# A change to a kernel

A Trainium2 kernel in raw Bass. Each change is traced through the code before it is run; then its result is given, and at the end why.

## The inputs

From the reference program:

~~~python
kernel_name = 'mk_decoder_preln_d1_seqx_r4_f0c4bc'
~~~

The reference program's inputs, by name, type and shape:

~~~text
x: float32 [16, 256, 512]
ctx_2048: float32 [16, 256, 512]
L0_attn_wq: float32 [512, 512]
L0_attn_wk: float32 [512, 128]
L0_attn_wv: float32 [512, 128]
L0_attn_wo: float32 [512, 512]
L0_xattn_theta_w: float32 [128, 256]
L0_xattn_theta_b: float32 [128]
L0_xattn_phi_w: float32 [128, 256]
L0_xattn_phi_b: float32 [128]
L0_xattn_g_w: float32 [128, 256]
L0_xattn_g_b: float32 [128]
L0_xattn_ln_gamma: float32 [128, 512]
L0_xattn_ln_beta: float32 [128, 512]
L0_xattn_out_w: float32 [256, 128]
L0_xattn_out_b: float32 [256]
L0_ffn_Wg: float32 [512, 8]
L0_ffn_w1: float32 [8, 512, 2048]
L0_ffn_w2: float32 [8, 2048, 512]
~~~

## The kernel

This version passes the check below. Parts that the changes do not touch are left out, as marked.

~~~python
from contextlib import ExitStack
import concourse.bass as bass
from concourse import mybir
F32 = mybir.dt.float32
F32R = mybir.dt.float32r
BF16 = mybir.dt.bfloat16
I32 = mybir.dt.int32
ALU = mybir.AluOpType
ACT = mybir.ActivationFunctionType
AX = mybir.AxisListType
P = 128
B, S, D = 16, 256, 512
NT = B * S // P
TPB = S // P
KD = D // P
H, G, HD = 32, 8, 16
REP = H // G
KVW = G * HD
QKV = D + 2 * KVW
LAT = 128
E, FF, TOPK = 8, 2048, 2
CAP = (5 * B * S * TOPK) // (4 * E)
NF = FF // P
SLOTS = E * CAP
BLK = CAP // 2
BT = BLK // P
# ... lines 27 to 32 stand in the diff
    if not (isinstance(value, int) and value <= 0):
        eng.wait_ge(sem, ONE + value)
def wait_apart(eng, sem, value, passed, start=ONE):
    if not (isinstance(value, int) and value <= 0):
        eng.wait_ge(sem, start + value).then_inc(passed, 1)
def f32(ap):
    return ap.bitcast(F32)
class Scope:
    def __init__(self, nc):
        self.nc = nc
        self.ctx = ExitStack()
        self.sems, self.zero_sems = [], []
    def __enter__(self):
        self.ctx.__enter__()
        return self
    def __exit__(self, *a):
        self.ctx.__exit__(*a)
        if self.sems:
            self.nc.clear_and_free_semaphores(self.sems + self.zero_sems)
            self.nc.all_engine_barrier()
    def sb(self, name, shape, dt=F32):
        return self.ctx.enter_context(self.nc.sbuf_tensor(name, shape, dt))
    def ps(self, name, shape, dt=F32):
        return self.ctx.enter_context(self.nc.psum_tensor(name, shape, dt))
    def sem(self, name):
        self.sems.append(self.nc.alloc_semaphore(name))
        return self.sems[-1]
    def zero_sem(self, name):
        self.zero_sems.append(self.nc.alloc_semaphore(name))
        return self.zero_sems[-1]
    def credit(self):
        engines = (self.nc.gpsimd, self.nc.scalar, self.nc.vector, self.nc.sync)
        for i, sem in enumerate(self.sems):
            engines[i % len(engines)].sem_inc(sem, ONE)
        self.nc.all_engine_barrier()
# ... lines 68 to 71 left out
def stage_constants(nc, io, t):
    with Scope(nc) as s:
        raw = {n: s.sb(f"raw_{n}", list(t[n][0].shape)) for n in t["split"]}
        ident_set, mask_set = s.sem("ident_zeroed"), s.sem("mask_zeroed")
# ... lines 76 to 80 left out
        names = list(t["split"])
        def parts(n, out, x):
            if n != "wqkv":
                return [(out[:], x[:])]
            pairs = [(out[:, k, 0:D].rearrange("p (h g d) -> p g h d", h=REP, g=G),
                      x[:, k, 0:D].rearrange("p (g h d) -> p g h d", h=REP, g=G)) for k in range(KD)]
            return pairs + [(out[:, :, D:], x[:, :, D:])]
        @block.sync
        def _(sp):
            for n in names:
                sp.dma_start(raw[n][:], io[n]).then_inc(raw_loaded[n], 16)
            for c in range(CH):
                sp.dma_start(t["x"][:, c, :], io["x_tiles"][c]).then_inc(tables_loaded, 16)
            sp.dma_start(t["cos"][:], io["cos"]).then_inc(tables_loaded, 16)
            sp.dma_start(t["sin"][:], io["sin"]).then_inc(tables_loaded, 16)
            for n in ("theta_b", "phi_b", "g_b"):
                sp.dma_start(t[n][:], io[n].rearrange("(p o) -> p o", o=1)).then_inc(tables_loaded, 16)
            sp.dma_start(t["out_b"][:], io["out_b"]).then_inc(tables_loaded, 16)
            for n in t["whole"]:
                sp.dma_start(t[n][:], io[n]).then_inc(tables_loaded, 16)
            sp.dma_start(t["gamma"][:], io["gamma"]).then_inc(tables_loaded, 16)
            sp.dma_start(t["beta"][:], io["beta"]).then_inc(tables_loaded, 16)
            sp.wait_ge(tables_loaded, ONE + 16 * (8 + CH + len(t["whole"])))
        @block.gpsimd
        def _(pool):
            pool.memset(t["ident"][:], 0.0).then_inc(ident_set, 1)
            pool.memset(t["identb"][:], 0.0).then_inc(ident_set, 1)
            pool.memset(t["mask"][:], 0.0).then_inc(mask_set, 1)
            pool.memset(t["ones"][:], 1.0)
            pool.memset(t["upper"][:], 1.0).then_inc(mask_set, 1)
            pool.memset(t["avg"][:], 1.0 / P)
            pool.memset(t["half"][:], -0.5)
            pool.memset(t["eps"][:], EPS)
            pool.wait_ge(ident_set, ONE + 2)
            for m in (t["ident"], t["identb"]):
# ... lines 116 to 122 stand in the diff
        @block.scalar
        def _(act):
            for n in names:
                act.wait_ge(raw_loaded[n], ONE + 16)
                for out, x in parts(n, t[n][0], raw[n]):
                    m = act.activation(out, x, ACT.Copy)
                m.then_inc(hi_done, 1)
        @block.vector
        def _(dve):
            for i, n in enumerate(names):
                dve.wait_ge(raw_loaded[n], ONE + 16)
                dve.wait_ge(hi_done, ONE + i + 1)
                for (out, x), (hi, _) in zip(parts(n, t[n][1], raw[n]), parts(n, t[n][0], raw[n])):
                    m = dve.tensor_tensor(out, x, f32(hi), ALU.subtract)
                m.then_inc(lo_done, 1)
def stage_qkv(nc, io, t):
    with Scope(nc) as s:
        x = t["x"]
        xn = s.sb("qkv_xn", [P, CH, D])
        xh = [s.sb(f"qkv_xh{c}", [P, KD, P], F32R) for c in range(CH)]
        xl = [s.sb(f"qkv_xl{c}", [P, KD, P], F32R) for c in range(CH)]
        st6 = s.sb("qkv_st6", [P, CH, 6])
        mv = s.sb("qkv_mv", [P, CH, 2])
        ve = s.sb("qkv_ve", [P, CH])
        rstd = s.sb("qkv_rstd", [P, CH])
        rc = s.sb("qkv_rc", [P, 2, D + KVW])
        rs = s.sb("qkv_rs", [P, 2, D + KVW])
        xT = [s.ps(f"qkv_xT{c}", [P, D]) for c in range(2)]
        proj = [s.ps(f"qkv_proj{c}", [P, 1024]) for c in range(2)]
        x_loaded = [s.sem(f"x_loaded{c}") for c in range(CH)]
        stats, moments, eps_added, rstd_ready = (s.sem(n) for n in ("stats", "moments", "eps_added", "rstd_ready"))
        xn_ready, xT_ready, xh_ready, xl_ready = (s.sem(n) for n in ("xn_ready", "xT_ready", "xh_ready", "xl_ready"))
        proj_ready, rot_cos, rot_sin, rot_done, v_done = (
            s.sem(n) for n in ("proj_ready", "rot_cos", "rot_sin", "rot_done", "v_done"))
        passed_pool, passed_dve = s.sem("qkv_passed_pool"), s.sem("qkv_passed_dve")
# ... lines 158 to 177 left out
        def _(pool):
            def rstd_of(n, c):
                pool.wait_ge(moments, ONE + n + 1)
                pool.tensor_tensor(ve[:, c:c + 1], mv[:, c, 1:2], t["eps"][:], ALU.add).then_inc(eps_added, 1)
# ... lines 182 to 187 left out
            def turn(j, split_next, norm_next):
                for c in range(CH):
# ... lines 190 to 192 left out
                    pool.tensor_tensor(t["act"][:, n, :], rc[:, c % 2, 0:D], rs[:, c % 2, 0:D],
                                       ALU.add).then_inc(rot_done, 1)
                    pool.tensor_tensor(t["k"][:, n, :], rc[:, c % 2, D:], rs[:, c % 2, D:],
                                       ALU.add).then_inc(rot_done, 1)
# ... lines 197 to 219 left out
        def _(dve):
            def statistics(j, c):
# ... lines 222 to 224 left out
                wait_apart(dve, stats, n + 1, passed_dve)
# ... lines 226 to 246 left out
            def turn(j, split_next, norm_next):
                for c in range(CH):
# ... lines 249 to 252 left out
                    cos = t["cos"][:, c % TPB, :].unsqueeze(1).to_broadcast([P, H + G, HD])
# ... lines 254 to 256 left out
                    for half in range(2):
                        a, b = half * HD // 2, (1 - half) * HD // 2
                        sin = t["sin"][:, c % TPB, a:a + HD // 2].unsqueeze(1).to_broadcast([P, H + G, HD // 2])
# ... lines 260 to 271 left out
        def _(pe):
            def transposes(n, c):
                pe.wait_ge(xn_ready, ONE + n + 1)
                wait(pe, xl_ready, n - 1)
                for k in range(KD):
                    m = pe.transpose(xT[c % 2][:, k * P:(k + 1) * P], xn[:, c, k * P:(k + 1) * P], t["ident"][:])
                m.then_inc(xT_ready, 1)
            def first():
                for c in range(CH):
                    transposes(c, c)
            def turn(j, split_next, norm_next):
                for c in range(CH):
                    n = CH * j + c
                    pe.wait_ge(xl_ready, ONE + n + 1)
                    wait(pe, v_done, n - 1)
                    for half in range(2):
                        a, b = half * 512, min(QKV, half * 512 + 512)
                        for k in range(KD):
                            m = split_passes(pe, proj[c % 2][:, a:b], (xh[c][:, k, :], xl[c][:, k, :]),
                                             [w[:, k, a:b] for w in t["wqkv"]], k == 0, k == KD - 1)
                    m.then_inc(proj_ready, 1)
                    if split_next:
                        transposes(n + CH, c)
            turns(pe, first, turn)
def stage_attention(nc, io, t):
    HALVES = 2 * B
    UN = 4
    PIECES = 12
    with Scope(nc) as s:
        qst = [s.sb(f"at_qst{i}", [P, TPB, REP, UN, 64], F32R) for i in range(2)]
        kst = s.sb("at_kst", [P, TPB, G, 64], F32R)
        qs = [s.sb(f"at_qs{i}", [P, 2, REP, S], F32R) for i in range(4)]
        ks = [s.sb(f"at_ks{i}", [P, 2, S], F32R) for i in range(4)]
        nb = [s.sb(f"at_nb{i}", [P, 2, 2, REP, TPB]) for i in range(2)]
        mT = [s.sb(f"at_mT{i}", [32, P], F32R) for i in range(2)]
        pT = [s.sb(f"at_pT{i}", [P, REP, P]) for i in range(8)]
        vc = [s.sb(f"at_vc{i}", [P, TPB, G, 32]) for i in range(2)]
        raw = [s.sb(f"at_raw{i}", [P, TPB, D]) for i in range(2)]
        den = s.sb("at_den", [P, 64])
        rec = s.sb("at_rec", [P, 64])
        recb = s.sb("at_recb", [P, TPB, D])
        st = [s.ps(f"at_st{i}", [P, REP, P]) for i in range(3)]
        ring = [s.ps(f"at_ring{i}", [P, D]) for i in range(4)]
        pv = s.ps("at_pv", [P, D])
        o_den, o_rec = io["o_den"], io["o_rec"]
        names = ("q_hi", "q_stacked", "q_turned", "q_act", "q_dve", "k_turned", "k_kept", "m_turned", "m_kept", "k_hi",
                 "k_stacked", "scores", "maxima", "shifted", "probs", "masked", "v_ready", "sums",
                 "sums_kept", "den_loaded", "den_turned", "rec_stored", "recb_loaded", "attn_done", "filled")
        sm = {n: s.sem("at_" + n) for n in names}
        m_loaded = [s.sem(f"at_m_loaded{i}") for i in range(4)]
        raw_moved = [s.sem(f"at_raw_moved{i}") for i in range(2)]
        passed_pool, passed_dve, passed_sp = (s.sem("at_passed_" + n) for n in ("pool", "dve", "sp"))
        wo = [x[:].rearrange("p u h g c -> p (u h g c)").rearrange("p (k n) -> p k n", n=D) for x in qst]
        left = t["k"][:].rearrange("p a c -> p (a c)").rearrange("p (k n) -> p k n", n=D)
        wo_raw, x_in = left[:, 0:KD, :], [left[:, KD + c, :] for c in range(CH)]
        ah, al = ([qs[i][:, c // 2, 2 * (c % 2):2 * (c % 2) + 2, :].rearrange("p h n -> p (h n)")
                   .rearrange("p (k n) -> p k n", n=P) for c in range(CH)] for i in range(2))
        y = ring
        st6 = s.sb("op_st6", [P, CH, 6])
        mv = s.sb("op_mv", [P, CH, 2])
        ve = s.sb("op_ve", [P, NT])
        op = {n: s.sem("op_" + n) for n in ("wo_loaded", "wo_hi", "wo_lo", "hi", "lo", "y_ready", "x1_done", "stats",
                                            "moments", "eps", "kept", "rstd_ready", "passed_pool", "passed_dve")}
        x_loaded = [s.sem(f"op_x_loaded{c}") for c in range(CH)]
        rounds = NT // CH
        s.credit()
        block = s.ctx.enter_context(nc.Block())
        BLOCKS = ((0, 0), (0, 1), (1, 1))
        TURNS = ("s0", "s1", "m", "qa", "s2", "s3", "s4", "s5", "qb", "qc", "s6", "s7", "s8", "s9", "qd", "k", "s10", "s11")
        QUERIES = {"qa": (0, 0), "qb": (0, 2), "qc": (1, 0), "qd": (1, 2)}
        def bank(e, name):
            return ring[(2 * e + TURNS.index(name)) % 4]
        def within(x, low, high):
            return not isinstance(x, int) or low <= x < high
        def steps(eng, first, step):
            first()
# ... lines 348 to 358 left out
        def _(sp):
            def step(j, w, q, e):
# ... lines 361 to 370 left out
                if within(h - 1, 0, HALVES):
                    wait_apart(sp, sm["m_kept"], h, passed_sp)
                    i = (2 * q + e - 1) % 4
                    for r in range(2):
                        sp.dma_start(f32(qs[i][64 * r + 48:64 * r + 49, :, :, :]).rearrange("p g h n -> p (g h n)"),
                                     f32(mT[i % 2][16 * r:16 * r + 16, :])).then_inc(m_loaded[i], 16)
                if e == 0 and within(j - 3, 0, B):
# ... lines 378 to 380 left out
                    sp.dma_start(recb[:].rearrange("p u n -> p (u n)"),
                                 o_rec.unsqueeze(1).to_broadcast([G, HD, TPB * D])).then_inc(sm["recb_loaded"], 16)
# ... lines 383 to 391 left out
                if isinstance(h, int) and HALVES - 3 <= h < HALVES + 1:
                    sp.wait_ge(sm["k_stacked"], ONE + B)
                    rows = io["wo"].rearrange("(a h d) c n -> c a d h n", h=REP, d=HD)[h - HALVES + 3]
                    for a in range(2):
                        g = 2 * (h - HALVES + 3) + a
                        sp.dma_start(wo_raw[HD * g:HD * g + HD, :, :], rows[a]).then_inc(op["wo_loaded"], 16)
# ... lines 398 to 408 left out
        def _(pool):
            def mask(h, set_slot):
                for u in range(UN):
                    wait_apart(pool, sm["probs"], h + u + 1, passed_pool)
                    x = pT[4 * set_slot + u]
                    pool.affine_select(out=x[:], in_=x[:], compare_op=ALU.is_ge, fill=0.0, base=0,
                                       pattern=[[0, REP], [1, P]], channel_multiplier=-1).then_inc(sm["masked"], 1)
# ... lines 416 to 423 left out
            def stack_q(h, e, b):
                wait_apart(pool, sm["q_turned"], 4 * h - 4, passed_pool)
                q = t["act"][:, bass.ds(TPB * b, TPB), :].rearrange("p u (h g d) -> p (u h) g d", h=REP, g=G)
# ... lines 427 to 437 left out
            def step(j, w, q, e):
                h = 2 * j + e
                live = within(h - 2, 0, HALVES)
                if live:
                    mask(PIECES * (h - 2), (3 * e) % 2)
# ... lines 443 to 459 left out
                if live:
                    mask(PIECES * (h - 2) + 8, (3 * e + 2) % 2)
            steps(pool, first, step)
            with pool.Fori(0, rounds) as j:
                wait_apart(pool, op["kept"], j + 1, op["passed_pool"])
                now = ve[:, bass.ds(CH * j, CH)]
                pool.tensor_tensor(now, t["mv1"][:, bass.ds(CH * j, CH), 1], t["eps"][:].to_broadcast([P, CH]),
                                   ALU.add).then_inc(op["eps"], 1)
                wait_apart(pool, op["eps"], j + 1, op["passed_pool"])
                pool.tensor_tensor(t["rstd1"][:, bass.ds(CH * j, CH), 0], now, t["half"][:].to_broadcast([P, CH]),
                                   ALU.pow).then_inc(op["rstd_ready"], 1)
        @block.scalar
        def _(act):
            def keep_q(h, i, name, x, n):
                act.wait_ge(sm["q_turned"], ONE + 4 * h + 1 + sorted(QUERIES).index(name))
                gh, c = QUERIES[name]
                act.activation(qs[i][:, gh, c:c + 2, :].rearrange("p h n -> p (h n)"), x[:], ACT.Copy,
                               scale=HD ** -0.5).then_inc(sm["q_act"], 1)
            def keep_sums(h, qb, i, b):
                act.wait_ge(sm["sums"], ONE + 3 * h + (1 if qb == 0 else 3))
                if qb == 0:
                    wait(act, raw_moved[i], 80 * b)
                act.activation(raw[i][:, qb, :], pv[:], ACT.Copy).then_inc(sm["sums_kept"], 1)
            def first():
                for n, name in enumerate(("qa", "qb", "qd")):
                    keep_q(0, 0, name, bank(1, name), n)
            def step(j, w, q, e):
                h = 2 * j + e
                for p in range(6):
                    if within(h - 2, 0, HALVES):
                        for r in range(2):
                            n = 2 * p + r
                            slot = (PIECES * e + n) % 8
                            act.wait_ge(sm["shifted"], ONE + PIECES * (h - 2) + n + 1)
# ... lines 494 to 505 left out
                    if p % 2 == 0 and within(h + 1, 0, HALVES):
                        name = ("qa", "qb", "qd")[p // 2]
# ... lines 508 to 510 left out
                            ONE + n // TPB + 1)
                wait(act, op["y_ready"], n - CH + 1)
                act.activation(ah[c].rearrange("p k n -> p (k n)"), t["act"][:, n, :], ACT.Copy).then_inc(op["hi"], 1)
            def first_splits():
                act.wait_ge(sm["q_turned"], ONE + 4 * HALVES)
                act.wait_ge(op["wo_loaded"], ONE + 16 * G)
                for k in range(KD):
                    act.activation(wo[0][:, k, :], wo_raw[:, k, :], ACT.Copy).then_inc(op["wo_hi"], 1)
                for c in range(CH):
                    split_hi(c, c)
            steps(act, first, step)
            with act.Fori(1, rounds) as j:
                for c in range(CH):
                    split_hi(CH * j + c, c)
        @block.vector
        def _(dve):
            def keep_q(h, i, x):
                dve.wait_ge(sm["q_turned"], ONE + 4 * h + 3)
                gh, c = QUERIES["qc"]
                dve.tensor_scalar(qs[i][:, gh, c:c + 2, :].rearrange("p h n -> p (h n)"), x[:], HD ** -0.5, None,
                                  ALU.mult).then_inc(sm["q_dve"], 1)
            def keep_k(h, i, x):
                dve.wait_ge(sm["k_turned"], ONE + h + 1)
                dve.tensor_copy(ks[i][:].rearrange("p g n -> p (g n)"), x[:]).then_inc(sm["k_kept"], 1)
            def first():
                for x in qst:
                    dve.memset(f32(x[:, :, :, :, 48:64]), 0.0).then_inc(sm["filled"], 1)
                dve.memset(f32(kst[:, :, :, 48:64]), 1.0).then_inc(sm["filled"], 1)
                for x in vc:
                    dve.memset(x[:], 1.0).then_inc(sm["filled"], 1)
                keep_q(0, 0, bank(1, "qc"))
                keep_k(0, 0, bank(1, "k"))
            def step(j, w, q, e):
                h = 2 * j + e
                for p in range(6):
# ... lines 546 to 556 stand in the diff
                        keep_k(h + 1, (2 * q + e + 1) % 4, bank(e, "k"))
                    if e == 1 and p == 5 and within(j - 2, 0, B):
                        dve.wait_ge(sm["den_loaded"], ONE + 16 * (j - 2) + 16)
                        wait_apart(dve, sm["rec_stored"], 16 * (j - 2), passed_dve)
                        dve.reciprocal(rec[:], den[:]).then_inc(sm["den_turned"], 1)
                    if p == 5 and isinstance(h, int) and h == HALVES + 1:
                        first_splits()
            def split_lo(n, c):
                dve.wait_ge(op["hi"], ONE + n + 1)
                dve.tensor_tensor(al[c].rearrange("p k n -> p (k n)"), t["act"][:, n, :],
                                  f32(ah[c]).rearrange("p k n -> p (k n)"), ALU.subtract).then_inc(op["lo"], 1)
            def project(j, ahead):
                for c in range(CH):
                    n = CH * j + c
                    dve.wait_ge(x_loaded[c], ONE + 16 * j + 16)
                    wait_apart(dve, op["y_ready"], n + 1, op["passed_dve"])
                    dve.tensor_tensor(t["act"][:, n, :], y[c][:], x_in[c], ALU.add).then_inc(op["x1_done"], 1)
                    if ahead:
                        split_lo(n + CH, c)
                    wait_apart(dve, op["x1_done"], n + 1, op["passed_dve"])
                    dve.bn_stats(st6[:, c, :], t["act"][:, n, :]).then_inc(op["stats"], 1)
                    wait_apart(dve, op["stats"], n + 1, op["passed_dve"])
                    dve.bn_aggr(mv[:, c, :], st6[:, c, :]).then_inc(op["moments"], 1)
                wait_apart(dve, op["moments"], CH * (j + 1), op["passed_dve"])
                dve.tensor_copy(t["mv1"][:, bass.ds(CH * j, CH), :], mv[:]).then_inc(op["kept"], 1)
            def first_splits():
                for k in range(KD):
                    dve.wait_ge(op["wo_hi"], ONE + k + 1)
                    dve.tensor_tensor(wo[1][:, k, :], wo_raw[:, k, :], f32(wo[0][:, k, :]), ALU.subtract)\
                        .then_inc(op["wo_lo"], 1)
                for c in range(CH):
                    split_lo(c, c)
            steps(dve, first, step)
            project(0, True)
            with dve.Fori(1, rounds - 1) as j:
# ... lines 592 to 594 left out
        def _(pe):
            def taken(h, e, name):
                at = TURNS.index(name)
                last, h = TURNS[at - 4], h if at >= 4 else h - 1
                if last[0] == "s" and within(h, 0, HALVES):
                    pe.wait_ge(sm["maxima"], ONE + PIECES * h + int(last[1:]) + 1)
# ... lines 601 to 604 left out
                if last == "qc" and within(h + 1, 0, HALVES):
                    pe.wait_ge(sm["q_dve"], ONE + h + 2)
                if last in ("qa", "qb", "qd") and within(h + 1, 0, HALVES):
                    pe.wait_ge(sm["q_act"], ONE + 3 * h + 4 + ("qa", "qb", "qd").index(last))
                return bank(e, name)
            def turn_q(h, e, name):
                x = taken(h, e, name)
                gh, c = QUERIES[name]
                if name == "qa":
                    pe.wait_ge(sm["q_stacked"], ONE + h + 2)
                for a in range(2):
                    for u in range(TPB):
                        m = pe.transpose(x[:, a * S + u * P:a * S + u * P + P],
                                         f32(qst[1 - e][:, u, c + a, 2 * gh:2 * gh + 2, :]).rearrange("p g c -> p (g c)"),
                                         t["ident"][:])
                m.then_inc(sm["q_turned"], 1)
            def turn_k(h, j, e):
                x = taken(h, e, "k")
                if e == 1:
                    pe.wait_ge(sm["k_stacked"], ONE + j + 2)
                for gh in range(2):
                    for u in range(TPB):
                        g = UN * (1 - e) + 2 * gh
                        m = pe.transpose(x[:, gh * S + u * P:gh * S + u * P + P],
                                         f32(kst[:, u, g:g + 2, :]).rearrange("p g c -> p (g c)"), t["ident"][:])
                m.then_inc(sm["k_turned"], 1)
            def turn_m(h, e):
                x = taken(h, e, "m")
                pe.wait_ge(sm["maxima"], ONE + PIECES * h)
                pe.transpose(x[0:32, 0:P], nb[1 - e][:].rearrange("p r g h u -> p (r g h u)"), t["ident"][:])\
                    .then_inc(sm["m_turned"], 1)
            def score(j, q, e, p):
                i = 2 * q + e
                width = P if p < 2 else S
                heads = range(REP) if p < 2 else range(p // 2 * 2 - 2, p // 2 * 2)
                banks = [taken(2 * j + e, e, f"s{2 * p + r}")[:].rearrange("p (h k) -> p h k", k=width) for r in range(2)]
# ... lines 641 to 652 stand in the diff
                    n = 2 * p + r
                    rows = slice(64 * r, 64 * r + 49)
                    wait(pe, sm["probs"], PIECES * h + n - 2)
                    pe.matmul(st[n % 3][:], ks[i][rows, p % 2, kb * P:kb * P + P],
                              qs[i][rows, p % 2, :, qb * P:qb * P + P], start=True, stop=True)\
                        .then_inc(sm["shifted"], 1)
            def values(h, e, k, par):
                if k == 1:
                    pe.wait_ge(sm["probs"], ONE + PIECES * h + 8)
                else:
                    pe.wait_ge(sm["masked"], ONE + 8 * h + (4 if k == 0 else 8))
                if k == 0:
                    wait(pe, sm["sums_kept"], 2 * h)
                if k == 1:
                    pe.wait_ge(sm["sums_kept"], ONE + 2 * h + 1)
                for u in range(UN):
                    m = pe.matmul(pv[32 * u:32 * u + 32, :], vc[par][:, BLOCKS[k][0], UN * e + u, :],
                                  pT[(PIECES * e + 4 * k + u) % 8][:], start=k < 2, stop=k != 1)
                m.then_inc(sm["sums"], 1)
            def first():
                pe.wait_ge(sm["filled"], ONE + 3)
                for name in sorted(QUERIES):
                    turn_q(-1, 1, name)
                pe.wait_ge(sm["q_act"], ONE + 3)
                pe.wait_ge(sm["q_dve"], ONE + 1)
                turn_k(-1, -1, 1)
            def step(j, w, q, e):
                h = 2 * j + e
                live_s, live_d = within(h, 0, HALVES), within(h - 2, 0, HALVES)
                i_s, i_d = (2 * q + e) % 4, (2 * q + e - 2) % 4
                if live_s:
                    pe.wait_ge(sm["q_act"], ONE + 3 * h + 3)
                    pe.wait_ge(sm["q_dve"], ONE + h + 1)
                    pe.wait_ge(sm["k_kept"], ONE + h + 1)
                if live_d:
                    pe.wait_ge(m_loaded[i_d], ONE + 32 * (w - 1 + q) + 32)
                for p in range(6):
# ... lines 690 to 695 left out
                    if within(h + 1, 0, HALVES):
                        for name in {0: ("qa",), 2: ("qb", "qc"), 4: ("qd",)}.get(p, ()):
# ... lines 698 to 723 left out
def stage_cross(nc, io, t):
# ... lines 725 to 729 left out
    with Scope(nc) as s:
# ... lines 731 to 742 left out
        bank = [[s.ps(f"cx_bank{c}_{i}", [P, 512]) for i in range(4)] for c in range(CB)]
# ... lines 744 to 793 left out
        names = ("xin", "ctx_res", "xin_hi", "xin_lo", "theta", "phi", "g", "theta_hi", "theta_lo",
                 "phi_hi", "phi_lo", "gT_kept", "gT_turned", "g_kept", "scores", "neg_max", "exp", "rinv", "norm", "turned",
# ... lines 796 to 799 left out
                 "placed", "exsum", "linked_last", "last_slots", "passed_dve", "passed_pe", "passed_pool")
        sm = {n: s.sem("cx_" + n) for n in names}
# ... lines 802 to 843 left out
        def _(pool):
# ... lines 845 to 850 left out
            def fold(g, x, out, last=None):
# ... lines 852 to 854 left out
                link(g, TT(a, x[:, :, 0:4], x[:, :, 4:8], ALU.add))
                link(g, TT(b, a[:, :, 0:2], a[:, :, 2:4], ALU.add))
                link(g, TT(out, b[:, :, 0], b[:, :, 1], ALU.add))
            def of_tiles(ap, g):
                return ap[:, :, bass.ds(GT * g, GT)]
            def constants():
                pool.iota(ei[:], pattern=[[1, E]], base=0, channel_multiplier=0).then_inc(sm["consts"], 1)
                pool.iota(ti[:], pattern=[[P, NT]], base=0, channel_multiplier=1).then_inc(sm["consts"], 1)
                pool.iota(empty[:, :, 0], pattern=[[0, P]], base=B * S, channel_multiplier=0).then_inc(sm["empty"], 1)
                pool.iota(empty[:, :, 1], pattern=[[0, P]], base=0, channel_multiplier=0).then_inc(sm["empty"], 1)
# ... lines 865 to 873 left out
                for k in range(TOPK):
                    TS(dump[:, k, :], tokenf[:], float(SLOTS + k * B * S), None, ALU.add).then_inc(sm["consts"], 1)
                pool.wait_ge(sm["consts"], ONE + 17)
                every = [P, NT, E]
                for k in range(TOPK):
                    TT(ecd[:, k, :, :], ec[:].unsqueeze(1).to_broadcast(every),
                       dump[:, k, :].unsqueeze(2).to_broadcast(every), ALU.subtract).then_inc(sm["consts"], 1)
                pool.wait_ge(sm["consts"], ONE + 19)
            def route_rank(g):
                count[0] = 0
                square = [P, GT, E, E]
                other, own = prb[:].unsqueeze(2).to_broadcast(square), prb[:].unsqueeze(3).to_broadcast(square)
                wait_apart(pool, sm["exsum"], g + 1, sm["passed_pool"])
                link(g, TT(prb[:], ex[:], exsum[:].unsqueeze(2).to_broadcast(W), ALU.mult))
                link(g, TT(pair[:], other, own, ALU.subtract))
                link(g, TT(pair[:], pair[:], least[:].unsqueeze(1).to_broadcast(square), ALU.add))
# ... lines 890 to 893 left out
            def route_count(g):
                TT(chosen[:], hot[:, 0, :, :], hot[:, 1, :, :], ALU.add)
                link(g, pool.tensor_copy(cum[:, 0, :], acc[:]))
                for a in range(1, GT):
                    link(g, TT(cum[:, a, :], cum[:, a - 1, :], chosen[:, a - 1, :], ALU.add))
                TT(acc[:], cum[:, GT - 1, :], chosen[:, GT - 1, :], ALU.add).then_inc(sm["chosen"], 1)
                link(g, TT(pick[:], hot[:], prb[:].unsqueeze(1).to_broadcast(KW), ALU.mult))
# ... lines 901 to 903 left out
                link(g, pool.tensor_copy(ch_val[:, :, :, 0],
                                         ti[:, bass.ds(GT * g, GT)].unsqueeze(1).to_broadcast([P, TOPK, GT])))
            def route_place(g):
                wait_apart(pool, sm["placed"], g + 1, sm["passed_pool"])
                link(g, TS(kept[:], place[:], float(CAP), None, ALU.is_lt))
                TT(hot[:], hot[:], kept[:].unsqueeze(1).to_broadcast(KW), ALU.mult)
                link(g, TT(pick[:], place[:].unsqueeze(1).to_broadcast(KW), ecd[:, :, bass.ds(GT * g, GT), :], ALU.add))
                link(g, TT(pick[:], pick[:], hot[:], ALU.mult))
                fold(g, pick[:].rearrange("p k a e -> p (k a) e"), slotf[:].rearrange("p k a -> p (k a)"))
                link(g, TT(slotf[:], slotf[:], of_tiles(dump[:], g), ALU.add))
# ... lines 914 to 924 left out
            def group_root(n, c):
                pool.wait_ge(sm["gvar"], ONE + n + 1)
                pool.tensor_tensor(gve[:, c:c + 1], gvar[:, c:c + 1], t["eps"][:], ALU.add).then_inc(sm["gve"], 1)
# ... lines 928 to 930 left out
            def row_root(n, c):
                pool.wait_ge(sm["moments"], ONE + TPB * (n + 1))
                pool.tensor_tensor(ve[:, c, :], mv[:, c, :, 1], t["eps"][:].to_broadcast([P, TPB]),
                                   ALU.add).then_inc(sm["eps"], 1)
                pool.wait_ge(sm["eps"], ONE + n + 1)
                pool.tensor_tensor(rstd[:, c, :], ve[:, c, :], t["half"][:].to_broadcast([P, TPB]),
# ... lines 937 to 1032 left out
        def _(dve):
# ... lines 1034 to 1042 left out
            def latent_lo(n, c, name):
                r2 = r2_of[name]
                dve.wait_ge(sm[name + "_hi"], ONE + n + 1)
                dve.scalar_tensor_tensor(R2[c][:, r2 + 1, :], bank[c][bank_of[name]][:], t[bias_of[name]][:],
                                         f32(R2[c][:, r2, :]), ALU.add, ALU.subtract).then_inc(sm[name + "_lo"], 1)
            def maximum(n, c, q):
                dve.wait_ge(sm["scores"], ONE + NTT * n + ORDER.index(q) + 1)
                dve.tensor_reduce(nmx[:, c, q:q + 1], bank[c][SCORE_BANK[q]][:], AX.X, ALU.max, negate=True)\
# ... lines 1051 to 1057 left out
            def keep_logits(n, c):
                wait_apart(dve, sm["logits"], n + 1, sm["passed_dve"])
                rows = bank[c][1][:, 0:TPB * E].rearrange("p (u e) -> p u e", u=TPB)
                dve.tensor_reduce(lgmx[:, TPB * c:TPB * c + TPB], rows, AX.X, ALU.max, negate=True)
                dve.tensor_copy(lg[:, TPB * c:TPB * c + TPB, :], rows).then_inc(sm["logits_kept"], 1)
            def residual(n, c, i):
                wait_apart(dve, stored[c], 32 * i, sm["passed_dve"])
                wait_apart(dve, ctx_loaded[c], 16 * i + 16, sm["passed_dve"])
                dve.tensor_tensor(res[c][:], ctx_in[c][:], t["act"][:, bass.ds(TPB * n, TPB), :],
                                  ALU.add).then_inc(sm["ctx_res"], 1)
            def invert_sums(g):
                wait_apart(dve, sm["route_exp"], GT * (g + 1), sm["passed_dve"])
                dve.reciprocal(exsum[:], exsum[:]).then_inc(sm["exsum"], 1)
            def placed(g):
                wait_apart(dve, sm["placing"], g + 1, sm["passed_dve"])
                dve.tensor_copy(place[:], bank[1][1][:, 64:64 + GT * E].rearrange("p (a e) -> p a e", e=E))\
                    .then_inc(sm["placed"], 1)
            def step(j, n, a):
# ... lines 1076 to 1082 left out
                if last:
                    wait_apart(dve, sm["row_stats"], n, sm["passed_dve"])
# ... lines 1085 to 1087 left out
                if last:
# ... lines 1089 to 1092 left out
                    dve.tensor_tensor(pmv[:, b, 1:2], pmv[:, b, 1:2], psq[:, b:b + 1], ALU.add)\
# ... lines 1094 to 1114 left out
                if last:
                    dve.wait_ge(sm["grstd"], ONE + n)
                    dve.wait_ge(sm["centred"], ONE + n)
                    dve.scalar_tensor_tensor(prob[b][:, 2, :], prob[b][:, 1, :], grstd[:, b:b + 1], t["beta"][:],
                                             ALU.mult, ALU.add).then_inc(sm["scaled"], 1)
# ... lines 1120 to 1133 left out
                if last:
                    dve.wait_ge(sm["ctx_res"], ONE + n)
                    for u in range(TPB):
                        dve.wait_ge(sm["out"], ONE + TPB * (n - 1) + u + 1)
                        dve.scalar_tensor_tensor(res[b][:, u, :], bank[b][u][:], t["out_b"][:, u:u + 1],
                                                 res[b][:, u, :], ALU.add, ALU.add).then_inc(sm["x2"], 1)
# ... lines 1140 to 1142 left out
                    wait_apart(dve, sm["stats"], TPB * n, sm["passed_dve"])
# ... lines 1144 to 1154 left out
            def last_group(g):
# ... lines 1156 to 1162 left out
                other, own = prb[:].unsqueeze(2).to_broadcast(square), prb[:].unsqueeze(3).to_broadcast(square)
                mine = slice(GT * g, GT * g + GT)
                tok = ti[:, mine].unsqueeze(1).to_broadcast([P, TOPK, GT])
# ... lines 1166 to 1169 left out
                link(TT(prb[:], ex[:], exsum[:].unsqueeze(2).to_broadcast(W), ALU.mult))
                link(TT(pair[:], own, other, ALU.subtract))
                link(TT(pair[:], pair[:], least[:].unsqueeze(1).to_broadcast(square), ALU.is_lt))
                link(dve.tensor_reduce(rank[:], pair[:], AX.X, ALU.add))
# ... lines 1174 to 1176 left out
                link(TT(chosen[:], hot[:, 0, :, :], hot[:, 1, :, :], ALU.add))
                for a in range(1, GT):
                    m = TT(cum[:, a, :], cum[:, a - 1, :], chosen[:, a - 1, :], ALU.add)
# ... lines 1180 to 1182 left out
                TT(pick[:], hot[:], prb[:].unsqueeze(1).to_broadcast(KW), ALU.mult).then_inc(sm["linked_last"], 1)
# ... lines 1184 to 1187 left out
                dve.tensor_reduce(ch_val[:, :, :, 1].bitcast(F32), pick[:], AX.X, ALU.add)\
# ... lines 1189 to 1194 left out
                TT(hot[:], hot[:], kept[:].unsqueeze(1).to_broadcast(KW), ALU.mult)
                link(TT(pick[:], place[:].unsqueeze(1).to_broadcast(KW), ecd[:, :, mine, :], ALU.add))
                link(TT(pick[:], pick[:], hot[:], ALU.mult))
                link(dve.tensor_reduce(slotf[:], pick[:], AX.X, ALU.add))
                TT(ch_slot[:], slotf[:], dump[:, :, mine], ALU.add).then_inc(sm["last_slots"], 1)
# ... lines 1200 to 1208 left out
        def _(pe):
# ... lines 1210 to 1233 left out
            def scores(n, c, tiles):
                for q in tiles:
                    split_passes(pe, bank[c][SCORE_BANK[q]][:],
                                 (R2[c][:, 0, q * P:(q + 1) * P], R2[c][:, 1, q * P:(q + 1) * P]),
                                 (R2[c][:, 2, :], R2[c][:, 3, :])).then_inc(sm["scores"], 1)
# ... lines 1239 to 1244 left out
            def step(j, n, a):
# ... lines 1246 to 1248 left out
                if this:
# ... lines 1250 to 1252 left out
                    scores(n, a, EARLY)
# ... lines 1254 to 1273 left out
                if this:
                    if old:
                        pe.wait_ge(sm["logits_kept"], ONE + n - 1)
                    scores(n, a, LATE)
# ... lines 1278 to 1317 left out
def stage_experts(nc, io, t):
    with Scope(nc) as s:
# ... lines 1320 to 1345 left out
        names = ("table_loaded", "table_f", "table_T", "padded", "filled", "slots_ready", "w_hi", "w_lo", "idx_col",
                 "row_cols", "x_turned", "x_hi", "x_lo", "hidden", "h_hi", "h_lo", "used", "rows_done",
                 "passed_pool", "passed_dve")
        sm = {n: s.sem("ex_" + n) for n in names}
# ... lines 1350 to 1381 left out
        def _(pool):
# ... lines 1383 to 1402 left out
            with pool.Fori(0, E) as e:
                for b in range(2):
# ... lines 1405 to 1414 left out
                    for i in range(BT):
                        wait_apart(pool, sm["rows_done"], BT * (m + 1) + i + 1, sm["passed_pool"])
                        pool.indirect_dma_start(io["out_rows"][:, :],
                                                bass.IndirectOffsetOnAxis(rows_out[:, i:i + 1], 0), ys[:, i, :], None,
                                                bounds_check=B * S - 1, oob_is_err=False).then_inc(rows_stored, 16)
# ... lines 1420 to 1452 left out
        def _(dve):
# ... lines 1454 to 1465 left out
            def add_rows(m):
                wait_apart(dve, rows_loaded, 16 * BT * (m + 1), sm["passed_dve"], start=0)
                wait_apart(dve, sm["used"], NF * (m + 1), sm["passed_dve"])
                for i in range(BT):
                    dve.scalar_tensor_tensor(ys[:, i, :], acc[i][:], slot_gate[:, bass.ds(BT * m + i, 1)], ys[:, i, :],
                                             ALU.mult, ALU.add).then_inc(sm["rows_done"], 1)
# ... lines 1472 to 1490 left out
            dve.tensor_scalar(filled[:], xb[:, 0:ST], float(B * S), None, ALU.is_lt).then_inc(sm["filled"], 1)
# ... lines 1492 to 1526 left out
            pe.wait_ge(sm["slots_ready"], ONE + 1)
            for i in range(BT):
                turn(0, i, 0, 0)
            def outputs(m, f):
                pe.wait_ge(sm["h_lo"], ONE + NF * m + f + 1)
                for i in range(BT):
                    if f == 0:
                        pe.wait_ge(sm["rows_done"], ONE + BT * m + i + 1)
                    hh, hl = (x[:].rearrange("p a n -> p (a n)")[:, i * P:(i + 1) * P] for x in h[f % 2])
                    q = split_passes(pe, acc[i][:], (hh, hl), [w[:, f, :] for w in w2], f == 0, f == NF - 1)
                q.then_inc(sm["used"], 1)
            def expert(e):
                for b in range(2):
                    m = 2 * e + b
                    pe.wait_ge(sm["x_lo"], ONE + BT * (m + 1))
                    for f in range(NF):
                        pe.wait_ge(sm["w_lo"], ONE + 2 * (NF * e + f + 1))
                        pe.wait_ge(sm["h_lo"], ONE + NF * m + f)
                        for k in range(KD):
                            for a, q in ((0, 0), (0, 1), (1, 0)):
                                for z in range(2):
                                    i = pe.matmul(hid[:, z, 0:HB], w1[a][:, f, k, :],
                                                  xT[b][q][:, k, z * HB:(z + 1) * HB], start=k == 0 and a + q == 0,
                                                  stop=k == KD - 1 and a == 1)
                        i.then_inc(sm["hidden"], 1)
                        if f in TURN:
                            turn(m + 1, TURN[f], 1 - b, e + b)
                        if f:
                            outputs(m, f - 1)
                        elif not (isinstance(m, int) and m == 0):
                            outputs(m - 1, NF - 1)
            experts(pe, expert)
            outputs(2 * E - 1, NF - 1)
def decoder_layer(nc, io):
    with Scope(nc) as s:
# ... lines 1562 to 1568 stand in the diff
        t["half"] = s.sb("half", [P, 1])
        t["eps"] = s.sb("eps", [P, 1])
        with Scope(nc) as a:
            t["act"] = a.sb("act", [P, NT, D])
            t["mv1"] = a.sb("mv1", [P, NT, 2])
            t["rstd1"] = a.sb("rstd1", [P, NT, 1])
            for n in ("theta_b", "phi_b", "g_b"):
                t[n] = a.sb(n + "_col", [P, 1])
            t["out_b"] = a.sb("out_b_col", [P, TPB])
            t["gamma"] = a.sb("gamma", [P, D])
            t["beta"] = a.sb("beta", [P, D])
            shapes = {"theta_w": [P, TPB, LAT], "phi_w": [P, TPB, LAT], "g_w": [P, TPB, LAT],
                      "out_w": [P, S], "router_w": [P, KD, E]}
            split = ("phi_w", "g_w")
            for n, shape in shapes.items():
                t[n] = [a.sb(f"{n}_{p}", shape, F32R) for p in ("hi", "lo")] if n in split else a.sb(n, shape)
            with Scope(nc) as q:
                t["k"] = q.sb("k", [P, NT, KVW])
                t["v"] = q.sb("v", [P, NT, G, HD])
                t["cos"] = q.sb("cos", [P, TPB, HD])
                t["sin"] = q.sb("sin", [P, TPB, HD])
                with Scope(nc) as w:
                    t["wqkv"] = [w.sb(f"wqkv_{p}", [P, KD, QKV], F32R) for p in ("hi", "lo")]
                    t["x"] = w.sb("x_in", [P, CH, D])
                    t["split"], t["whole"] = ["wqkv", *split], [n for n in shapes if n not in split]
                    stage_constants(nc, io, t)
                    stage_qkv(nc, io, t)
                stage_attention(nc, io, t)
            stage_cross(nc, io, t)
        stage_experts(nc, io, t)
def build(nc, arrays, out):
    io = {}
    for name, (shape, dt) in arrays.items():
        io[name] = nc.dram_tensor(f"in_{name}_dram", shape, dt, kind="ExternalInput").ap()
    xn3 = nc.dram_tensor("xn3_dram", [B * S, D], F32, kind="Internal").ap()
    io["table"] = nc.dram_tensor("slot_table_dram", [SLOTS + TOPK * B * S, 2], I32, kind="Internal").ap()
    io["xn3"] = xn3
    io["o_den"] = nc.dram_tensor("o_den_dram", [2, G, TPB * D], F32, kind="Internal").ap()
    io["o_rec"] = nc.dram_tensor("o_rec_dram", [G, TPB * D], F32, kind="Internal").ap()
# ... lines 1608 to 1613 left out
def kernel(x, ctx_2048, L0_attn_wq, L0_attn_wk, L0_attn_wv, L0_attn_wo, L0_xattn_theta_w, L0_xattn_theta_b,
# ... lines 1615 to 1627 left out
    angle = np.arange(S, dtype=np.float32)[:, None] * inv_freq[None, :]
# ... lines 1629 to 1654 left out
    out = nc.dram_tensor("out_dram", [B, S, D], F32, kind="ExternalOutput").ap()
# ... lines 1656 to 1658 left out
~~~

## The check

Each version is built for the chip and then run in the instruction-level simulator with its race detector on. The run must end, and the outputs must be finite and agree with the reference within bounds. A version can fail by a data race, a semaphore race, a deadlock, NaN or inf, wrong values, a read of memory that it has not written, or a refusal by the build. The simulator fills memory that was never written with NaN and refuses most reads of bytes that still belong to an earlier tile.

## Change 1, to the kernel above

~~~diff
--- before.py
+++ after.py
@@ -27,6 +27,7 @@
 ST = SLOTS // P
 EPS = 1e-5
 MASKED = -1e30
+LARGEST = 3e38
 ONE = 1
 CH = 4
 def wait(eng, sem, value):
@@ -116,7 +117,7 @@
                 pool.affine_select(out=m[:], in_=m[:], compare_op=ALU.not_equal, fill=1.0, base=0,
                                    pattern=[[-1, P]], channel_multiplier=1)
             pool.wait_ge(mask_set, ONE + 2)
-            pool.affine_select(out=t["mask"][:], in_=t["mask"][:], compare_op=ALU.is_ge, fill=MASKED, base=0,
+            pool.affine_select(out=t["mask"][:, P:S], in_=t["mask"][:, P:S], compare_op=ALU.is_ge, fill=MASKED, base=0,
                                pattern=[[-1, P]], channel_multiplier=1)
             pool.affine_select(out=t["upper"][:], in_=t["upper"][:], compare_op=ALU.is_gt, fill=0.0, base=0,
                                pattern=[[1, P]], channel_multiplier=-1)
@@ -546,11 +547,20 @@
                     if within(h, 0, HALVES):
                         for r in range(2):
                             n = 2 * p + r
-                            heads, qb = (slice(0, REP), 0) if p < 2 else (slice(p // 2 * 2 - 2, p // 2 * 2), 1)
-                            dve.wait_ge(sm["scores"], ONE + PIECES * h + n + 1)
-                            dve.tensor_reduce(nb[e][:, r, p % 2, heads, qb],
-                                              bank(e, f"s{n}")[:].rearrange("p (h k) -> p h k", h=heads.stop - heads.start),
-                                              AX.X, ALU.max, negate=True).then_inc(sm["maxima"], 1)
+                            x = bank(e, f"s{n}")
+                            if p < 2:
+                                dve.wait_ge(sm["scores"], ONE + PIECES * h + n + 1)
+                                dve.tensor_reduce(nb[e][:, r, p % 2, :, 0], x[:].rearrange("p (h k) -> p h k", h=REP),
+                                                  AX.X, ALU.max, negate=True).then_inc(sm["maxima"], 1)
+                                continue
+                            wait_apart(dve, sm["scores"], PIECES * h + n + 1, passed_dve)
+                            width, qb, heads = S, 1, range(p // 2 * 2 - 2, p // 2 * 2)
+                            for c, a in enumerate(heads):
+                                y = x[:, c * width:c * width + width]
+                                m = dve.tensor_tensor_reduce(y, y,
+                                                             t["mask"][:, S - width:S], -1.0, LARGEST, ALU.add, ALU.min,
+                                                             nb[e][:, r, p % 2, a, qb:qb + 1])
+                            m.then_inc(sm["maxima"], 1)
                     if p == 2 and within(h + 1, 0, HALVES):
                         keep_q(h + 1, (2 * q + e + 1) % 4, bank(e, "qc"))
                     if p == 4 and within(h + 1, 0, HALVES):
@@ -641,12 +651,14 @@
                 for c, n in enumerate(heads):
                     for r in range(2):
                         rows = slice(64 * r, 64 * r + 48)
-                        pe.matmul(banks[r][:, c, :], qs[i][rows, p % 2, n, width - P:width],
-                                  ks[i][rows, p % 2, 0:width], start=True, stop=False, skip_group_check=True)
-                for r in range(2):
-                    pe.matmul(banks[r][:, :, width - P:width], t["identb"][:],
-                              t["mask"][:].unsqueeze(1).to_broadcast([P, len(heads), P]), start=False, stop=True,
-                              skip_group_check=True).then_inc(sm["scores"], 1)
+                        m = pe.matmul(banks[r][:, c, :], qs[i][rows, p % 2, n, width - P:width],
+                                      ks[i][rows, p % 2, 0:width], start=True, stop=p >= 2, skip_group_check=True)
+                        if p >= 2 and c == len(heads) - 1:
+                            m.then_inc(sm["scores"], 1)
+                if p < 2:
+                    for r in range(2):
+                        pe.matmul(banks[r][:], t["identb"][:], t["mask"][:, P:S].unsqueeze(1).to_broadcast([P, REP, P]),
+                                  start=False, stop=True, skip_group_check=True).then_inc(sm["scores"], 1)
             def shifted(h, i, p):
                 kb, qb = BLOCKS[p // 2]
                 for r in range(2):
@@ -1562,7 +1574,7 @@
         t = {}
         t["ident"] = s.sb("ident", [P, P])
         t["identb"] = s.sb("identb", [P, P], BF16)
-        t["mask"] = s.sb("mask", [P, P], BF16)
+        t["mask"] = s.sb("mask", [P, S], BF16)
         t["ones"] = s.sb("ones", [P, P])
         t["upper"] = s.sb("upper", [P, P])
         t["avg"] = s.sb("avg", [P, P])
~~~

### Trace

1. The diff, in order.
 - `LARGEST = 3e38` is a new constant.
 - In `stage_constants`, the causal `affine_select` now acts on `t["mask"][:, P:S]` only.
 - The DVE `step` in `stage_attention`: for `p < 2` it keeps `tensor_reduce`. For `p >= 2` it uses `wait_apart` and two `tensor_tensor_reduce` calls per bank, which write the `ring` bank in place and one `nb` column each; `maxima` rises on the second.
 - PE `score`: for `p >= 2` the mask matmul is gone, `stop=True`, and `scores` rises on the last head's matmul. For `p < 2` the mask matmul reads `t["mask"][:, P:S]`.
 - `t["mask"]` grows from `[P, P]` to `[P, S]` bf16.

2. The mask contents. Do columns 0..127 hold anything before the DVE reads them? `pool.memset(t["mask"][:], 0.0).then_inc(mask_set, 1)` covers all 256 columns. The select runs after `pool.wait_ge(mask_set, ONE + 2)`, which both mask_set increments must meet. It leaves columns 128..255 with 0 where partition >= column and -1e30 elsewhere. The pattern `[[-1, P]]` has 128 counts, as the slice does. The left half stays zero. PE and DVE read it in a later stage; leaving `Scope` runs `all_engine_barrier`. Every byte is written under that name.

3. PE for `p < 2`. Width is P, `banks[r]` is `[P, 4, 128]`, and `banks[r][:]` equals the former `banks[r][:, :, 0:128]`. The mask slice has 128 columns, broadcast to 4 heads, so N = 512 in one bank. The `start` and `stop` flags are the same as before, since `stop=p >= 2` is False here. Two scores increments, r = 0 then r = 1, remain.

4. PE for `p = 2`: width 256, heads 0 and 1. Each matmul has K = 48 and N = 256; head c lands at columns 256c. Does the second head's `start=True` spoil the first? The Trainium skill's PSUM page says it clears the written bits of the bank and leaves data. Nothing accumulates afterwards, so both halves stay. For p = 5, heads are 2 and 3, again c = 0, 1.

5. Does `scores` count right? Order is c0r0, c0r1, c1r0, c1r1; increments go on c1r0 and c1r1, two per p and twelve per h, so `PIECES * h + n + 1` still fits. On n = 4 the DVE waits for five plus ONE, met by c1r0 of p = 2. Is c0r0 finished by then? The Trainium skill's TensorE page states that matmuls start and end in program order. The two row tiles r = 0 and 1 write different ring banks (s4, s5), so the row-tile collision does not arise.

6. DVE trips. For `p < 2`, `nb[e][:, r, p % 2, :, 0]` is the former slice(0, REP) with qb 0. `continue` only leaves the r loop's turn; `keep_q` and `keep_k` sit at the p level. For p = 2, r = 0: n = 4, heads 0, 1, `y` is columns 0:256, then 256:512; destination column is `nb[e][:, 0, 0, a, 1:2]`. At p = 5, r = 1: n = 11, heads 2, 3, `nb[e][:, 1, 1, a, 1:2]`. All sixteen (r, g, h) entries at u = 1 get written across p = 2..5, each once, as the old slices did.

7. Value: (score + mask) times -1, reduced by min from 3e38, gives -max(score + mask). That matches `negate=True` on a max. The largest magnitude, 1e30, and the start 3e38 are finite in fp32. Query rows 128..255 see keys 0..127 unmasked and keys 128..255 causally, which is mask columns 0..255; `t["mask"][:, S - width:S]` with width 256 is the whole. The argument order (scale, initial value, op0, op1, accumulator) is what the call implies; its definition is not printed, a residual risk.

8. Operands. One input in PSUM, one in SBUF, which respects the one-PSUM-tensor-input limit; the PSUM output is fp32 at 4-byte elements. The in-place output has exactly the input's pattern, and a PSUM operand excludes the 2-port mode whose half splitting upsets overlapping operands. The two SBUF operands, mask and the accumulator column, begin on partition 0. The bf16 mask is only an input.

9. Is the overwritten bank needed later? `taken` hands the bank to the next user after `maxima` reaches `PIECES * h + n + 1`. The probabilities come from `shifted`, which recomputes into `st`. So the in-place write spoils no reader. The increment sits on the second reduce; the ScalarE/VectorE queue is strict FIFO per the Trainium skill's PSUM page, and each earlier DVE instruction is drained before the next begins, so the first reduce's bank and `nb` accesses lie before it.

10. `nb` reuse: `turn_m` waits `maxima` for `PIECES * h`, all of h-1, and transposes `nb[1 - e]`. The writes to `nb[e]` keep their places in the DVE stream. Between the two reduces nothing passes from one to the other: their columns and bank halves differ.

11. Names and waits. `y` shadows `y = ring` only inside `step`; `project` is a separate function and still sees ring. `passed_dve` gains 8 per h, 256 in all, from the DVE alone; no printed wait reads it. The removed `dve.wait_ge(sm["scores"], ...)` is replaced by a wait of the same value. No cycle gets a new edge.

12. Space in attention: outer and `act`-level tensors, `k`, `v` near 112 KB; attention tensors 16384 + 4096 + 32768 + 8192 + 256 + 1024 + 16384 + 4096 + 8192 + 512 + 4096 + 256 = 96256. Outer bytes: 65536 + 384 + 12 + 8 + 4096 + 6272 + 33024 = 109332, plus ident, identb, mask (now 512), ones, upper, avg, half, eps = 2824. The sum is 208412, against about 212,800, or about 208 KiB. It fits. Cross and expert totals cannot be formed; growth is 256 bytes.

13. Forecast: no fault was found. The riskiest access is the in-place `tensor_tensor_reduce` on the ring bank, closed by the `maxima` wait in `taken`. The unprinted signature and the small growth in unseen stages are what is left.

Verdict before the run: it passes the check (chance of passing: 80 in 100).

### Result

The version passed the check. It also gave the right result on a Trainium2 chip.

## Why change 1 passed

A near version failed with a data race:

~~~text
RaceCondition: Single-core race (core 0)
WRITE(at_most) without proper synchronization with prior op WRITE(at_most) which is DVE instruction #243, but this WRITE is only synchronized with DVE instructions through #240.
Prior Instruction I-3620 : DVE TENSOR_TENSOR_REDUCE_ADD_MIN out=[dt.bfloat16@at_most_set:[[256, 128], [1, 256]], dt.float32@at_nb0_set+1:[[32, 128], [1, 1]]] in=[dt.float32@at_ring2_set:[[512, 128], [1, 256]], dt.bfloat16@mask_set:[[256, 128], [1, 256]], 300000000000000000000000000000000000000, -1] isa_opcode=174 verify=True op_name=TENSOR_TENSOR_REDUCE_ADD_MIN rd1_en=True subdim=0 shape=CustomDveShape.TTSS imm2=0.0 row=1 perf_max=0 stateful=False 
[cut]
~~~

From that version to this one:

~~~diff
--- before.py
+++ after.py
@@ -309,5 +309,4 @@
         vc = [s.sb(f"at_vc{i}", [P, TPB, G, 32]) for i in range(2)]
         raw = [s.sb(f"at_raw{i}", [P, TPB, D]) for i in range(2)]
-        most = s.sb("at_most", [P, S], BF16)
         den = s.sb("at_den", [P, 64])
         rec = s.sb("at_rec", [P, 64])
@@ -558,5 +557,6 @@
                             width, qb, heads = S, 1, range(p // 2 * 2 - 2, p // 2 * 2)
                             for c, a in enumerate(heads):
-                                m = dve.tensor_tensor_reduce(most[:, 0:width], x[:, c * width:c * width + width],
+                                y = x[:, c * width:c * width + width]
+                                m = dve.tensor_tensor_reduce(y, y,
                                                              t["mask"][:, S - width:S], -1.0, LARGEST, ALU.add, ALU.min,
                                                              nb[e][:, r, p % 2, a, qb:qb + 1])
~~~

Each `tensor_tensor_reduce` must write a full elementwise result, and this was the likeliest place to break. Here the destination is `y = x[:, c * width:c * width + width]`: columns 0–255 for c = 0 and 256–511 for c = 1. The accumulator columns `nb[e][:, r, p % 2, a, qb:qb + 1]` differ too. The two reduces of a bank therefore share no output byte. A later write to that bank is ordered through PE: `taken` waits on `maxima`, the matmul refills the bank, and the DVE waits on `scores`.

The near version sent every elementwise result to the same `most[:, 0:width]`. Its message names `WRITE(at_most)` against the prior DVE #243, with synchronisation only through #240. The prior instruction reads `at_ring2` from its start and writes `at_nb0+1`, which is p = 2, r = 0, a = 0. The later one is not named; likely it is the c = 1 reduce, which has no wait before it. The deciding rule, that two DVE writes to the same bytes need synchronisation, comes from the message. Nothing printed reads `most`, so harm on a chip is unlikely, though not run. The passing version did run correctly on the chip.

The trace in hindsight. The forecast was right. Step 10 decided it: "their columns and bank halves differ", with step 9 supplying the bank reuse through `taken`. Step 9 is false where it says "each earlier DVE instruction is drained before the next begins": the VectorE page says a next op that is not held starts earlier and that the DRAIN is no data-visibility fence, and the message refuses two DVE writes to the same bytes that only the queue orders. The order used there for `maxima` needs only in-order completion, which the checker accepted. Recounting confirms 16 entries, 256 increments and 208412 bytes. Step 7 guessed the argument order, and steps 12 and 13 left the later stages' space open; the build and the correct result settle both.

To carry over. When a Vector reduce gains an elementwise output nobody needs, check whether back-to-back instructions write it to the same bytes with no wait between them. Disjoint outputs whose reuse passes through another engine's semaphore avoid that.
